# A change to a kernel

A Trainium2 kernel in Tile for eight cores. Each change is traced through the code before it is run; then its result is given, and at the end why.

## The inputs

From the reference program:

~~~python
kernel_name = 'mk_decoder_preln_d1_seqx_r8_b0f0e4'
~~~

The reference program's inputs, by name, type and shape, before any split over the cores:

~~~text
x: bfloat16 [64, 64, 128]
ctx_1024: bfloat16 [64, 64, 128]
L0_attn_Wv: bfloat16 [128, 128]
L0_attn_bv: bfloat16 [128]
L0_attn_Wo: bfloat16 [128, 128]
L0_attn_bo: bfloat16 [128]
L0_ffn_router_w: bfloat16 [7, 128]
L0_ffn_routing_bias: bfloat16 [7]
L0_ffn_sw1: bfloat16 [352, 128]
L0_ffn_sw2: bfloat16 [128, 352]
L0_ffn_sw3: bfloat16 [352, 128]
L0_ffn_ew1: bfloat16 [7, 352, 128]
L0_ffn_ew2: bfloat16 [7, 128, 352]
L0_ffn_ew3: bfloat16 [7, 352, 128]
~~~

## The kernel

This version passes the check below.

~~~python
import concourse.bass as bass
import concourse.tile as tile
from concourse import mybir
from concourse.libnrt import PhysicalAddress
from concourse.libnrt import get_dma_mask_from_physical, logical_to_physical_core_id
F32 = mybir.dt.float32
BF16 = mybir.dt.bfloat16
I32 = mybir.dt.int32
F16 = mybir.dt.float16
ACT = mybir.ActivationFunctionType
ALU = mybir.AluOpType
AX = mybir.AxisListType
ENG = mybir.EngineType
CORES = ("core_a", "core_b", "hbm")
def input_shard_spec():
    return {"x": (CORES, None, None), "ctx_1024": (CORES, None, None)}
def kernel(tc, ins, outs):
    nc = tc.nc
    with tc.sbuf_pool(name="sb", bufs=1) as sb, tc.sbuf_pool(name="fb", bufs=1) as fb, tc.psum_pool(name="ps", bufs=5) as psp, tc.psum_pool(name="pl", bufs=3) as plp, \
            nc.allow_non_contiguous_dma(reason="small weights"), nc.allow_low_precision(reason="bf16 data"):
        body(tc, nc, ins, outs, sb, fb, psp, plp)
def body(tc, nc, ins, outs, sb, fb, psp, plp):
    out = outs[0]
    I = 352
    NF = 8
    def ps(dt=F32):
        n = 512 if dt == F32 else 1024
        return psp.tile([128, n], dt, name="ps", tag="ps")
    def pl():
        return plp.tile([128, 512], F32, name="pl", tag="pl")
    xn = sb.tile([128, 4, 128], BF16, name="xn")
    x_v = ins["x"].rearrange("(c m x) q d -> c (x q) m d", c=2, m=2)
    nc.sync.dma_start(out=xn[:, 0:2, :], in_=x_v[0])
    nc.scalar.dma_start(out=xn[:, 2:4, :], in_=x_v[1])
    nc.scalar.preload_act_table_set("natural_log_exp_and_others")
    wvT = sb.tile([128, 128], BF16, name="wvT")
    nc.sync.dma_start_transpose(out=wvT[:], in_=ins["L0_attn_Wv"][:, :])
    woT = sb.tile([128, 128], BF16, name="woT")
    nc.sync.dma_start_transpose(out=woT[:], in_=ins["L0_attn_Wo"][:, :])
    ctxT = sb.tile([128, 512], BF16, name="ctxT")
    nc.sync.dma_start_transpose(out=ctxT[:], in_=ins["ctx_1024"].rearrange("b q d -> (b q) d"))
    ident = sb.tile([128, 128], BF16, name="ident")
    nc.vector.memset(ident[:], 1.0)
    mk = sb.tile([128, 4, 4], F32, name="mk")
    nc.vector.memset(mk[:], 1.0)
    nc.gpsimd.affine_select(out=ident[:], in_=ident[:], pattern=[[-1, 128]], base=0, channel_multiplier=1,
                            compare_op=ALU.is_equal, fill=0.0)
    nc.gpsimd.affine_select(out=mk[:], in_=mk[:], pattern=[[-32, 4], [-8, 4]], base=0, channel_multiplier=1,
                            compare_op=ALU.is_ge, fill=0.0)
    nc.gpsimd.affine_select(out=mk[:], in_=mk[:], pattern=[[32, 4], [8, 4]], base=7, channel_multiplier=-1,
                            compare_op=ALU.is_ge, fill=0.0)
    ones = sb.tile([1, 128], BF16, name="ones")
    nc.vector.memset(ones[:], 1.0)
    eps = sb.tile([128, 1], F32, name="eps")
    nc.vector.memset(eps[:], 1e-5)
    vbd = [sb.tile([128, 4, 16, 2, 9], BF16, name="vbd%d" % a) for a in range(2)]
    for a in range(2):
        nc.vector.memset(vbd[a][:], 0.0)
        for b2 in range(2):
            nc.vector.memset(vbd[a][64 * b2:64 * b2 + 64, :, :, b2, 8:9], 1.0)
    mask = sb.tile([128, 4], F32, name="mask")
    nc.vector.tensor_reduce(out=mask[:], in_=mk[:].rearrange("p g j -> p j g"), axis=AX.X, op=ALU.add)
    bv = sb.tile([128, 1], BF16, name="bv")
    nc.gpsimd.dma_start(out=bv[:], in_=ins["L0_attn_bv"].rearrange("(p o) -> p o", o=1))
    bvr = sb.tile([1, 128], BF16, name="bvr")
    nc.gpsimd.dma_start(out=bvr[:], in_=ins["L0_attn_bv"].rearrange("(o p) -> o p", o=1))
    xr = sb.tile([128, 2, 2, 128], BF16, name="xr")
    for c in range(2):
        for gh in range(2):
            for gp in range(2):
                q0 = 32 * gh + 16 * gp
                nc.gpsimd.dma_start(out=xr[64 * gp:64 * gp + 64, c, gh, :], in_=ins["x"][4 * c:4 * c + 4, q0:q0 + 16, :])
    wo_s = nc.dram_tensor("wo_s", [8, 16, 128], BF16)
    nc.gpsimd.dma_start(out=wo_s.rearrange("d l e -> l d e"), in_=woT[:])
    bo = sb.tile([128, 128], BF16, name="bo")
    nc.gpsimd.dma_start(out=bo[:], in_=ins["L0_attn_bo"].rearrange("(o p) -> o p", o=1).broadcast_to([128, 128]))
    cs = sb.tile([128, 4, 128], BF16, name="cs")
    c_v = ins["ctx_1024"].rearrange("(c m x) q d -> c m q x d", c=2, m=2)
    for c in range(2):
        for m in range(2):
            nc.gpsimd.dma_start(out=cs[64 * m:64 * m + 64, 2 * c:2 * c + 2, :], in_=c_v[c, m])
    wor = sb.tile([128, 16, 128], BF16, name="wor")
    nc.gpsimd.dma_start(out=wor[:].rearrange("p l e -> p (l e)"),
                      in_=wo_s.rearrange("d l e -> d (l e)").unsqueeze(0).broadcast_to([16, 8, 2048]))
    rwT = sb.tile([128, 7], BF16, name="rwT")
    nc.gpsimd.dma_start(out=rwT[:], in_=ins["L0_ffn_router_w"].rearrange("e c -> c e"))
    rb = sb.tile([128, 7], BF16, name="rb")
    nc.gpsimd.dma_start(out=rb[:], in_=ins["L0_ffn_routing_bias"].rearrange("(o e) -> o e", o=1).broadcast_to([128, 7]))
    CAP = 160
    NS = 7 * CAP
    iota = sb.tile([128, NS], F16, name="iota")
    nc.gpsimd.iota(iota[:], pattern=[[1, NS]], base=0, channel_multiplier=0, allow_small_or_imprecise_dtypes=True)
    pidx = sb.tile([128, 9], F32, name="pidx")
    nc.gpsimd.iota(pidx[:, 0:7], pattern=[[CAP, 7]], base=0, channel_multiplier=1, allow_small_or_imprecise_dtypes=True)
    for e in range(8):
        nc.gpsimd.iota(pidx[32 * (e % 4):32 * (e % 4) + 32, 7 + e // 4:8 + e // 4], pattern=[[0, 1]],
                       base=CAP * e + 128 if e < 7 else -64, channel_multiplier=1, allow_small_or_imprecise_dtypes=True)
    erow = sb.tile([1, 4, 7], BF16, name="erow")
    nc.gpsimd.iota(erow[:], pattern=[[0, 4], [CAP, 7]], base=0, channel_multiplier=0, allow_small_or_imprecise_dtypes=True)
    wrow = sb.tile([128, 7], F32, name="wrow")
    nc.gpsimd.iota(wrow[:], pattern=[[1, 7]], base=0, channel_multiplier=0, allow_small_or_imprecise_dtypes=True)
    nc.gpsimd.tensor_scalar(out=wrow[:], in0=wrow[:], scalar1=2.0 ** -21, scalar2=1.0, op0=ALU.mult, op1=ALU.add)
    rev = sb.tile([128, 7], F32, name="rev")
    nc.gpsimd.iota(rev[:], pattern=[[-1, 7]], base=7, channel_multiplier=0, allow_small_or_imprecise_dtypes=True)
    ltri = sb.tile([128, 128], BF16, name="ltri")
    nc.gpsimd.memset(ltri[:], 1.0)
    nc.gpsimd.affine_select(out=ltri[:], in_=ltri[:], pattern=[[1, 128]], base=-1, channel_multiplier=-1, compare_op=ALU.is_ge, fill=0.0)
    zrow = sb.tile([1, 512], BF16, name="zrow")
    nc.gpsimd.memset(zrow[:], 0.0)
    onesb = sb.tile([128, 128], BF16, name="onesb")
    nc.gpsimd.memset(onesb[:], 1.0)
    onesh = sb.tile([128, 128], F16, name="onesh")
    nc.gpsimd.memset(onesh[:], 1.0)
    identh = sb.tile([128, 128], F16, name="identh")
    nc.gpsimd.tensor_copy(out=identh[:], in_=ident[:])
    xres = sb.tile([128, 2, 2, 128], F32, name="xres")
    nc.gpsimd.tensor_tensor(out=xres[:], in0=xr[:], in1=bo[:].unsqueeze(1).unsqueeze(1).broadcast_to([128, 2, 2, 128]), op=ALU.add)
    for b2 in range(2):
        s = slice(64 * b2, 64 * b2 + 64)
        nc.gpsimd.tensor_copy(out=vbd[1][s, :, :, b2, 0:8], in_=cs[s].rearrange("p r (h d) -> p r h d", d=8))
    perm = sb.tile([128, 2, 2, 128], BF16, name="perm")
    nc.gpsimd.memset(perm[:], 0.0)
    iv = ident[:].rearrange("p (g m x r) -> p m x g r", g=2, m=2, x=2)
    for gh in range(2):
        for m in range(2):
            nc.gpsimd.tensor_copy(out=perm[:, gh, m].rearrange("p (x h g r) -> p h x g r", x=2, h=2, g=2)[:, gh], in_=iv[:, m])
    w1T = sb.tile([128, NF * I], BF16, name="w1T")
    w3T = sb.tile([128, NF * I], BF16, name="w3T")
    w2T = sb.tile([128, 3, NF, 128], BF16, name="w2T")
    ew1 = ins["L0_ffn_ew1"].rearrange("e i c -> (e i) c")
    ew3 = ins["L0_ffn_ew3"].rearrange("e i c -> (e i) c")
    ew2 = ins["L0_ffn_ew2"].rearrange("e c i -> (e c) i")
    T = nc.sync.dma_start_transpose
    T(out=w1T[:, 7 * I:], in_=ins["L0_ffn_sw1"][:, :])
    T(out=w3T[:, 7 * I:], in_=ins["L0_ffn_sw3"][:, :])
    T(out=w2T[:, 0:2, 7, :], in_=ins["L0_ffn_sw2"][:, 0:256])
    T(out=w2T[:, 2, 7, :], in_=ins["L0_ffn_sw2"][:, 224:352])
    T(out=w1T[:, :7 * I], in_=ew1)
    T(out=w3T[:, :7 * I], in_=ew3)
    T(out=w2T[:, 0:2, 0:7, :].rearrange("p k e c -> p k (e c)"), in_=ew2[:, 0:256])
    T(out=w2T[:, 2, 0:7, :].rearrange("p e c -> p (e c)"), in_=ew2[:, 224:352])
    def layernorm(xin, nt, tag):
        st = sb.tile([128, nt, 6], F32, name="st" + tag)
        mv = sb.tile([128, nt, 2], F32, name="mv" + tag)
        for i in range(nt):
            nc.vector.bn_stats(out=st[:, i, :], in_=xin[:, i, :])
        for i in range(nt):
            nc.vector.bn_aggr(out=mv[:, i, :], in_=st[:, i, :])
        lg = sb.tile([128, nt], F32, name="lg" + tag)
        rs = sb.tile([128, nt], F32, name="rs" + tag)
        nc.scalar.activation(out=lg[:], in_=mv[:, :, 1], func=ACT.Ln, bias=eps[:])
        nc.scalar.activation(out=rs[:], in_=lg[:], func=ACT.Exp, scale=-0.5)
        xl = sb.tile([128, nt, 128], BF16, name="xl" + tag)
        for i in range(nt):
            nc.vector.tensor_scalar(out=xl[:, i, :], in0=xin[:, i, :], scalar1=mv[:, i, 0:1], scalar2=rs[:, i:i + 1],
                                    op0=ALU.subtract, op1=ALU.mult)
        return xl
    def transposes(xl, nt):
        tp = ps(BF16)
        for i in range(nt):
            nc.tensor.transpose(tp[:, 128 * i:128 * i + 128], xl[:, i, :], ident[:])
        return tp
    rds = sb.tile([128, 4, 16, 2], F32, name="rds")
    def safe_scores(kT, k0, qm, c, tag):
        es = [sb.tile([128, 2, 4, 64], BF16, name="E%s%d%d" % (tag, c, g)) for g in range(4)]
        mx = sb.tile([128, 4, 2], F32, name="mx%s%d" % (tag, c))
        df = sb.tile([128, 4, 2, 64], F32, name="df%s%d" % (tag, c))
        pe = sb.tile([128, 4, 128], BF16, name="pe%s%d" % (tag, c))
        for g in range(4):
            r = slice(32 * g, 32 * g + 32)
            S = ps()
            Sv = S[:].rearrange("p (j m k) -> p j m k", j=4, m=2)
            for j in range(4):
                for m in range(2):
                    for X in range(2):
                        nc.tensor.matmul(Sv[64 * X:64 * X + 64, j, m, :], lhsT=qm[r, j, 2 * m + X, :], rhs=kT[r, k0(m, X):k0(m, X) + 64],
                                         start=True, stop=True)
            nc.vector.tensor_reduce(out=mx[:], in_=Sv, axis=AX.X, op=ALU.max)
            nc.vector.tensor_tensor(out=df[:], in0=Sv, in1=mx[:].unsqueeze(3).broadcast_to([128, 4, 2, 64]), op=ALU.subtract)
            nc.scalar.activation(out=pe[:], in_=df[:].rearrange("p j m k -> p j (m k)"), func=ACT.Exp, scale=8 ** -0.5)
            tp = ps(BF16)
            for j in range(4):
                nc.tensor.transpose(tp[:, 128 * j:128 * j + 128], pe[:, j, :], ident[:])
            for X in range(2):
                nc.vector.tensor_copy(out=es[g][:, X], in_=tp[:, 0:512].rearrange("p (j x q) -> p x j q", j=4, x=2)[:, X])
        return es
    def scores(kT, k0, qm, c, tag):
        S = [ps() for g in range(4)]
        for X in range(2):
            for m in range(2):
                for g in range(4):
                    r = slice(32 * g, 32 * g + 32)
                    nc.tensor.matmul(S[g][64 * m:64 * m + 64, 256 * X:256 * X + 256].rearrange("p (j q) -> p j q", j=4),
                                     lhsT=kT[r, k0(m, X):k0(m, X) + 64],
                                     rhs=qm[r, :, 2 * m + X, :], start=True, stop=True)
        es = []
        for g in range(4):
            e = sb.tile([128, 2, 4, 64], BF16, name="E%s%d%d" % (tag, c, g))
            nc.scalar.activation(out=e[:].rearrange("p a b c -> p (a b c)"), in_=S[g][:], func=ACT.Exp, scale=8 ** -0.5)
            es.append(e)
        return es
    def pv(es, v, c, tag, dt):
        O = ps()
        Ov = O[:, 0:288].rearrange("p (h b d) -> p h b d", h=16, b=2)
        for g in range(4):
            for j in range(4):
                for X in range(2):
                    nc.tensor.matmul(Ov[64 * X:64 * X + 64, 4 * g + j].rearrange("p b d -> p (b d)"), lhsT=es[g][:, X, j, :],
                                     rhs=v[:, 2 * c + X, 4 * g + j].rearrange("p b d -> p (b d)"), start=True, stop=True)
        rd = rds[:, 2 * (tag == "b") + c]
        nc.vector.reciprocal(out=rd, in_=Ov[:, :, :, 8])
        on = sb.tile([128, 2, 128], dt, name="on%s%d" % (tag, c))
        nc.vector.tensor_tensor(out=on[:].rearrange("p b (h d) -> p h b d", d=8), in0=Ov[:, :, :, 0:8],
                                in1=rd.unsqueeze(3).broadcast_to([128, 16, 2, 8]), op=ALU.mult)
        return on
    bvf = sb.tile([128, 1], F32, name="bvf")
    qkv = []
    for c in range(2):
        xl1 = layernorm(xn[:, 2 * c:2 * c + 2, :], 2, "a%d" % c)
        tp = transposes(xl1, 2)
        xlT = sb.tile([128, 256], BF16, name="xlT%d" % c)
        nc.scalar.copy(out=xlT[:], in_=tp[:, 0:256])
        if c == 0:
            nc.vector.tensor_copy(out=bvf[:], in_=bv[:])
        pp = ps()
        nc.tensor.matmul(pp[:, 0:256], lhsT=wvT[:], rhs=xlT[:], start=True, stop=True)
        pT = sb.tile([128, 256], BF16, name="pT%d" % c)
        nc.scalar.activation(out=pT[:], in_=pp[:, 0:256], func=ACT.Identity, bias=bvf[:])
        pm = sb.tile([128, 4, 4, 64], BF16, name="pm%d" % c)
        for j in range(4):
            nc.vector.tensor_scalar(out=pm[:, j].rearrange("p x q -> p (x q)"), in0=pT[:], scalar1=mask[:, j:j + 1], scalar2=None, op0=ALU.mult)
        qkv.append((xlT, pT, pm))
    x1 = [None] * 2
    x2 = [None] * 2
    xl3s = [None] * 2
    xl3T = sb.tile([128, 512], BF16, name="xl3T")
    last_pool = []
    def layer(c, scores):
        xlT, pT, pm = qkv[c]
        es1 = scores(pT, lambda m, X: 128 * m + 64 * X, pm, c, "a")
        vp = ps()
        for X in range(2):
            o = vp[:, 128 * X:128 * X + 128]
            for m in range(2):
                k0 = 128 * m + 64 * X
                nc.tensor.matmul(o[64 * m:64 * m + 64], lhsT=xlT[:, k0:k0 + 64], rhs=wvT[:], start=True, stop=False)
                nc.tensor.matmul(o[64 * m:64 * m + 64], lhsT=ones[:, 0:64], rhs=bvr[:], start=False, stop=True)
        for m in range(2):
            s = slice(64 * m, 64 * m + 64)
            nc.vector.tensor_copy(out=vbd[0][s, 2 * c:2 * c + 2, :, m, 0:8], in_=vp[s, 0:256].rearrange("p (r h d) -> p r h d", r=2, d=8))
        yield
        on = pv(es1, vbd[0], c, "a", BF16)
        yield
        tps = [transposes(on, 2) for i in range(2)]
        oTs = [sb.tile([128, 10, 4, 4, 4], BF16, name="oTv%d" % c), sb.tile([128, 6, 4, 4, 4], BF16, name="oTs%d" % c)]
        tl = [tp[:, 0:256].rearrange("p (z l) -> p l z", l=16) for tp in tps]
        for y in range(4):
            nc.vector.tensor_tensor(out=oTs[0][:, :, y], in0=tl[0][:, 0:10, 4 * y:4 * y + 4].unsqueeze(2).broadcast_to([128, 10, 4, 4]),
                                    in1=mask[:].unsqueeze(1).unsqueeze(3).broadcast_to([128, 10, 4, 4]), op=ALU.mult)
        for j in range(4):
            nc.scalar.mul(out=oTs[1][:, :, :, j, :], in_=tl[1][:, 10:16].rearrange("p l (y q) -> p l y q", y=4), mul=mask[:, j:j + 1])
        yield
        A = [ps() for g in range(2)]
        for l in range(16):
            for g in range(4):
                r = slice(32 * g, 32 * g + 32)
                p0 = 64 * (g % 2)
                nc.tensor.matmul(A[g // 2][p0:p0 + 64, 0:128], lhsT=oTs[l // 10][r, l % 10].rearrange("p y j q -> p (y j q)"), rhs=wor[r, l, :],
                                 start=l == 0, stop=l == 15)
        x1[c] = sb.tile([128, 2, 128], F32, name="x1%d" % c)
        for gh in range(2):
            nc.vector.tensor_tensor(out=x1[c][:, gh, :], in0=A[gh][:, 0:128], in1=xres[:, c, gh, :], op=ALU.add)
        yield
        xl2 = layernorm(x1[c], 2, "b%d" % c)
        yield
        tps = [transposes(xl2, 2) for i in range(2)]
        qm = sb.tile([128, 4, 4, 64], BF16, name="qm%d" % c)
        for j in (0, 2, 1, 3):
            o = qm[:, j].rearrange("p x (h r) -> p h x r", h=4)
            i = tps[j // 2][:, 0:256].rearrange("p (h x r) -> p h x r", h=4, x=4)
            if j > 1:
                nc.scalar.mul(out=o, in_=i, mul=mask[:, j:j + 1])
            else:
                nc.vector.tensor_scalar(out=o, in0=i, scalar1=mask[:, j:j + 1], scalar2=None, op0=ALU.mult)
        es2 = (scores(ctxT, lambda m, X: 64 * (4 * c + 2 * m + X), qm, c, "b"))
        yield
        hl = [sb.tile([128, 2, 128], BF16, name="hl%d%d" % (c, i)) for i in range(2)]
        nc.gpsimd.tensor_copy(out=hl[0][:], in_=x1[c][:])
        last_pool[:] = [nc.gpsimd.tensor_tensor(out=hl[1][:], in0=x1[c][:], in1=hl[0][:], op=ALU.subtract)]
        xp = pl()
        for m in range(2):
            for i in range(4):
                nc.tensor.matmul(xp[:, 128 * m:128 * m + 128], lhsT=perm[:, i % 2, m, :], rhs=hl[i // 2][:, i % 2, :], start=i == 0, stop=i == 3)
        yield
        on = pv(es2, vbd[1], c, "b", F32)
        x2[c] = sb.tile([128, 2, 128], F32, name="x2%d" % c)
        nc.vector.tensor_tensor(out=x2[c][:], in0=xp[:, 0:256].rearrange("p (m d) -> p m d", m=2), in1=on[:], op=ALU.add)
        yield
        xl3 = layernorm(x2[c], 2, "c%d" % c)
        xl3s[c] = xl3
        tp = transposes(xl3, 2)
        nc.vector.tensor_copy(out=xl3T[:, 256 * c:256 * c + 256], in_=tp[:, 0:256])
    pmax = sb.tile([128, 4], F32, name="pmax")
    oh = sb.tile([128, 4, 7], BF16, name="oh")
    def router():
        lg = sb.tile([128, 4, 7], F32, name="lgt")
        pr_ = sb.tile([128, 4, 7], F32, name="probs")
        eq = sb.tile([128, 4, 7], F32, name="eq")
        fst = sb.tile([128, 4], F32, name="fst")
        lp = ps()
        for i in range(4):
            nc.tensor.matmul(lp[:, 7 * i:7 * i + 7], lhsT=xl3T[:, 128 * i:128 * i + 128], rhs=rwT[:], start=True, stop=True)
        nc.vector.tensor_tensor(out=lg[:], in0=lp[:, 0:28].rearrange("p (t e) -> p t e", t=4),
                                in1=rb[:].unsqueeze(1).broadcast_to([128, 4, 7]), op=ALU.add)
        nc.vector.tensor_scalar(out=lg[:], in0=lg[:], scalar1=50.0, scalar2=-50.0, op0=ALU.min, op1=ALU.max)
        nc.scalar.activation(out=pr_[:], in_=lg[:], func=ACT.Tanh, scale=0.5)
        nc.vector.tensor_scalar(out=pr_[:], in0=pr_[:], scalar1=0.5, scalar2=0.5, op0=ALU.mult, op1=ALU.add)
        nc.vector.tensor_reduce(out=pmax[:], in_=pr_[:], axis=AX.X, op=ALU.max)
        nc.vector.tensor_tensor(out=eq[:], in0=pr_[:], in1=pmax[:].unsqueeze(2).broadcast_to([128, 4, 7]), op=ALU.is_equal)
        nc.vector.tensor_tensor(out=eq[:], in0=eq[:], in1=rev[:].unsqueeze(1).broadcast_to([128, 4, 7]), op=ALU.mult)
        nc.vector.tensor_reduce(out=fst[:], in_=eq[:], axis=AX.X, op=ALU.max)
        nc.vector.tensor_tensor(out=oh[:], in0=eq[:], in1=fst[:].unsqueeze(2).broadcast_to([128, 4, 7]), op=ALU.is_equal)
    xg = sb.tile([128, NS], BF16, name="xg")
    slot = sb.tile([128, 4], F32, name="slot")
    dmin = sb.tile([128, 4], F32, name="dmin")
    dg = sb.tile([128, 4, 128], F16, name="dg")
    pms = []
    xgps = []
    def dispatch(c):
        lp = ps()
        for i in range(2):
            o = lp[:, 7 * i:7 * i + 7]
            nc.tensor.matmul(o, lhsT=xl3T[:, 256 * c + 128 * i:256 * c + 128 * i + 128], rhs=rwT[:], start=True, stop=False)
            nc.tensor.matmul(o, lhsT=ones[:], rhs=rb[0:1, :], start=False, stop=True)
        z = sb.tile([128, 2, 7], F32, name="z%d" % c)
        nc.vector.tensor_scalar(out=z[:], in0=lp[:, 0:14].rearrange("p (t e) -> p t e", t=2), scalar1=50.0, scalar2=-50.0,
                                op0=ALU.min, op1=ALU.max)
        d = sb.tile([128, 2, 7], F32, name="d%d" % c)
        nc.scalar.activation(out=d[:], in_=z[:], func=ACT.Exp, scale=-1.0)
        nc.vector.scalar_tensor_tensor(out=d[:], in0=d[:], scalar=1.0, in1=wrow[:].unsqueeze(1).broadcast_to([128, 2, 7]),
                                       op0=ALU.add, op1=ALU.mult)
        dm = dmin[:, 2 * c:2 * c + 2]
        nc.vector.tensor_reduce(out=dm, in_=d[:], axis=AX.X, op=ALU.min)
        ohc = oh[:, 2 * c:2 * c + 2, :]
        nc.vector.tensor_tensor(out=ohc, in0=d[:], in1=dm.unsqueeze(2).broadcast_to([128, 2, 7]), op=ALU.is_equal)
        cum = ps()
        cv = cum[:, 0:14].rearrange("p (t e) -> p t e", t=2)
        nc.tensor.matmul(cv, lhsT=ones[:], rhs=erow[:, 0:2, :], start=True, stop=False)
        for t in range(2 * c):
            nc.tensor.matmul(cv, lhsT=onesb[:], rhs=oh[:, t:t + 1, :].broadcast_to([128, 2, 7]), start=False, stop=False)
        nc.tensor.matmul(cv[:, 1:2], lhsT=onesb[:], rhs=oh[:, 2 * c:2 * c + 1, :], start=False, stop=False)
        nc.tensor.matmul(cv, lhsT=ltri[:], rhs=ohc, start=False, stop=True)
        sl = sb.tile([128, 2, 7], F32, name="sl%d" % c)
        nc.vector.tensor_tensor(out=sl[:], in0=cv, in1=ohc, op=ALU.mult)
        nc.vector.tensor_reduce(out=slot[:, 2 * c:2 * c + 2], in_=sl[:], axis=AX.X, op=ALU.add)
        yield
        for t in (2 * c, 2 * c + 1):
            p_ = sb.tile([128, NS], BF16, name="pm_%d" % t)
            nc.vector.tensor_scalar(out=p_[:], in0=iota[:], scalar1=slot[:, t:t + 1], scalar2=None, op0=ALU.is_equal)
            pms.append(p_)
        yield
        for i in range(2):
            if c == 0:
                xgps.append(pl())
            for t in (2 * c, 2 * c + 1):
                nc.tensor.matmul(xgps[i][:], lhsT=xl3s[c][:, t % 2, :], rhs=pms[t][:, 512 * i:512 * i + 512], start=t == 0, stop=t == 3)
        yield
        for t in (2 * c, 2 * c + 1):
            nc.scalar.mul(out=dg[:, t, :], in_=identh[:], mul=slot[:, t:t + 1])
    chunks = [layer(0, scores), layer(1, scores)]
    routes = [dispatch(0), dispatch(1)]
    for c in (0, 1, 0, 1, 0, 1, 0, 1, 0, 0, 1, 1, 0, 1, 0, 1, 0):
        next(chunks[c], 0)
    next(routes[0])
    assert next(chunks[1], 0) == 0
    next(routes[0])
    next(routes[1])
    next(routes[0])
    pool_mark = last_pool[0].ins.name
    nc.gpsimd.memset(w2T[0:32, 2, :, :], 0.0)
    tc.keep_in_program_order(nc.scalar.preload_act_table_set("silu_and_others"))
    hs = []
    for k in range(3):
        k0 = 7 * I + (0, 128, 224)[k]
        h1 = ps()
        h3 = ps()
        nc.tensor.matmul(h1[:], lhsT=w1T[:, k0:k0 + 128], rhs=xl3T[:], start=True, stop=True)
        nc.tensor.matmul(h3[:], lhsT=w3T[:, k0:k0 + 128], rhs=xl3T[:], start=True, stop=True)
        s = sb.tile([128, 512], BF16, name="s%d" % k)
        nc.scalar.activation(out=s[:], in_=h1[:], func=ACT.Silu)
        hs.append((s, h3))
    gsh = []
    def shared_g():
        s, h3 = hs[len(gsh)]
        g = sb.tile([128, 512], BF16, name="g%d" % len(gsh))
        nc.vector.tensor_tensor(out=g[:], in0=s[:], in1=h3[:], op=ALU.mult)
        gsh.append(g)
    for g in routes:
        next(g, 0)
    shared_g()
    for _ in routes[1]:
        pass
    nc.scalar.copy(out=xg[:, 0:512], in_=xgps[0][:])
    shared_g()
    nc.scalar.copy(out=xg[:, 512:1024], in_=xgps[1][:])
    shared_g()
    xgp = ps()
    for t in range(4):
        nc.tensor.matmul(xgp[:, 0:NS - 1024], lhsT=xl3s[t // 2][:, t % 2, :], rhs=pms[t][:, 1024:NS], start=t == 0, stop=t == 3)
    nc.scalar.copy(out=xg[:, 1024:NS], in_=xgp[:, 0:NS - 1024])
    ysb = sb.tile([128, 9, 128], BF16, name="ysb")
    nc.gpsimd.memset(ysb[96:128, 8, :], 0.0)
    yov = pl()
    ges = []
    def hidden(e):
        h1 = ps()
        h3 = ps()
        for k in range(3):
            k0 = e * I + (0, 128, 224)[k]
            nc.tensor.matmul(h1[:, CAP * k:CAP * k + CAP], lhsT=w1T[:, k0:k0 + 128], rhs=xg[:, CAP * e:CAP * e + CAP], start=True, stop=True)
        for k in range(3):
            k0 = e * I + (0, 128, 224)[k]
            nc.tensor.matmul(h3[:, CAP * k:CAP * k + CAP], lhsT=w3T[:, k0:k0 + 128], rhs=xg[:, CAP * e:CAP * e + CAP], start=True, stop=True)
        s = sb.tile([128, 3 * CAP], BF16, name="se%d" % e)
        nc.scalar.activation(out=s[:], in_=h1[:, 0:3 * CAP], func=ACT.Silu)
        g = sb.tile([128, 3, CAP], BF16, name="ge%d" % e)
        nc.vector.tensor_tensor(out=g[:].rearrange("p k n -> p (k n)"), in0=s[:], in1=h3[:, 0:3 * CAP], op=ALU.mult)
        ges.append(g)
    def down(e):
        y = ps()
        o = 32 * (e % 4)
        for k in range(3):
            nc.tensor.matmul(y[:, 0:128], lhsT=ges[e][:, k, 0:128], rhs=w2T[:, k, e, :], start=k == 0, stop=k == 2)
        for k in range(3):
            nc.tensor.matmul(yov[o:o + 32, 128 * (e // 4):128 * (e // 4) + 128], lhsT=ges[e][:, k, 128:160], rhs=w2T[:, k, e, :],
                             start=k == 0, stop=k == 2)
        nc.scalar.copy(out=ysb[:, e, :], in_=y[:, 0:128])
    srow = sb.tile([128, 512], F16, name="srow")
    pmT = sb.tile([128, 9, 512], BF16, name="pmT")
    pc = sb.tile([128, 4], F32, name="pc")
    tw = sb.tile([128, 4], F32, name="tw")
    rtw = sb.tile([128, 4], F32, name="rtw")
    csh = sb.tile([128, 4], F32, name="csh")
    pw = sb.tile([128, 4], F32, name="pw")
    acc = sb.tile([128, 4, 128], F32, name="acc")
    def slot_rows():
        srp = ps()
        nc.tensor.matmul(srp[:], lhsT=onesh[:], rhs=dg[:].rearrange("p t q -> p (t q)"), start=True, stop=True)
        nc.scalar.copy(out=srow[:], in_=srp[:])
    def back(h, eng):
        eng.tensor_scalar(out=pmT[:, h, :], in0=srow[:], scalar1=pidx[:, h:h + 1], scalar2=None, op0=ALU.is_equal)
    pfast = sb.tile([128, 4], F32, name="pfast")
    def weights(pmax):
        nc.vector.tensor_scalar(out=pc[:], in0=pmax[:], scalar1=1e-8, scalar2=1.0 - 1e-8, op0=ALU.max, op1=ALU.min)
        nc.vector.tensor_scalar(out=tw[:], in0=pc[:], scalar1=0.5, scalar2=1e-8, op0=ALU.add, op1=ALU.add)
        nc.vector.tensor_scalar(out=tw[:], in0=tw[:], scalar1=0.5, scalar2=2.0, op0=ALU.max, op1=ALU.min)
        nc.vector.reciprocal(out=rtw[:], in_=tw[:])
        nc.vector.tensor_scalar(out=csh[:], in0=rtw[:], scalar1=0.5, scalar2=None, op0=ALU.mult)
        nc.vector.tensor_tensor(out=pw[:], in0=pc[:], in1=rtw[:], op=ALU.mult)
    def sums():
        nc.vector.reciprocal(out=pfast[:], in_=dmin[:])
        weights(pfast)
        ysh = ps()
        for t in range(4):
            for k in range(3):
                nc.tensor.matmul(ysh[:, 128 * t:128 * t + 128], lhsT=gsh[k][:, 128 * t:128 * t + 128], rhs=w2T[:, k, 7, :],
                                 start=k == 0, stop=k == 2)
        for t in range(4):
            nc.vector.scalar_tensor_tensor(out=acc[:, t, :], in0=ysh[:, 128 * t:128 * t + 128], scalar=csh[:, t:t + 1],
                                           in1=x2[t // 2][:, t % 2, :], op0=ALU.mult, op1=ALU.add)
    ok = sb.tile([128, 128], F32, name="ok")
    okm = sb.tile([128, 1], F32, name="okm")
    okb = sb.tile([128, 1], BF16, name="okb")
    bad = sb.tile([1, 1], I32, name="bad")
    def check():
        rv = rds[:].rearrange("p a h m -> p (a h m)")
        nc.gpsimd.tensor_scalar(out=ok[:], in0=rv, scalar1=1e-30, scalar2=None, op0=ALU.is_gt)
        ok2 = sb.tile([128, 128], F32, name="ok2")
        nc.gpsimd.tensor_scalar(out=ok2[:], in0=rv, scalar1=1e30, scalar2=None, op0=ALU.is_lt)
        nc.gpsimd.tensor_tensor(out=ok[:], in0=ok[:], in1=ok2[:], op=ALU.mult)
        cnt = ps()
        for t in range(4):
            nc.tensor.matmul(cnt[:, 0:7], lhsT=onesb[:], rhs=oh[:, t, :], start=t == 0, stop=t == 3)
        cmx = sb.tile([128, 1], F32, name="cmx")
        nc.vector.tensor_reduce(out=cmx[:], in_=cnt[:, 0:7], axis=AX.X, op=ALU.max)
        csm = sb.tile([128, 1], F32, name="csm")
        nc.vector.tensor_reduce(out=csm[:], in_=cnt[:, 0:7], axis=AX.X, op=ALU.add)
        nc.vector.tensor_scalar(out=csm[:], in0=csm[:], scalar1=512.0, scalar2=None, op0=ALU.is_equal)
        nc.vector.tensor_reduce(out=okm[:], in_=ok[:], axis=AX.X, op=ALU.min)
        nc.vector.scalar_tensor_tensor(out=okb[:], in0=cmx[:], scalar=float(CAP), in1=okm[:], op0=ALU.is_le, op1=ALU.mult)
        nc.vector.tensor_tensor(out=okb[:], in0=okb[:], in1=csm[:], op=ALU.mult)
        tot = ps()
        nc.tensor.matmul(tot[0:1, 0:1], lhsT=okb[:], rhs=onesb[:, 0:1], start=True, stop=True)
        nc.vector.tensor_scalar(out=bad[:], in0=tot[0:1, 0:1], scalar1=-1.0, scalar2=128.0, op0=ALU.mult, op1=ALU.add)
    hidden(0)
    slot_rows()
    back(7, nc.gpsimd)
    back(8, nc.gpsimd)
    hidden(1)
    down(0)
    hidden(2)
    down(1)
    back(0, nc.vector)
    back(1, nc.vector)
    sums()
    check()
    for e in range(3, 7):
        hidden(e)
        down(e - 1)
        back(e - 1, nc.vector)
    back(6, nc.vector)
    down(6)
    nc.vector.tensor_copy(out=ysb[:, 7, :], in_=yov[:, 0:128])
    nc.vector.tensor_copy(out=ysb[0:96, 8, :], in_=yov[0:96, 128:256])
    yr = pl()
    nc.tensor.matmul(yr[:], lhsT=zrow[:, 0:128], rhs=zrow[:], start=True, stop=False)
    for h in range(9):
        for t in range(4):
            nc.tensor.matmul(yr[:, 128 * t:128 * t + 128], lhsT=pmT[:, h, 128 * t:128 * t + 128], rhs=ysb[:, h, :], start=False, stop=h == 8 and t == 3)
    mine = sb.tile([128, 4, 128], BF16, name="mine")
    for t in range(4):
        nc.vector.scalar_tensor_tensor(out=mine[:, t, :], in0=yr[:, 128 * t:128 * t + 128], scalar=pw[:, t:t + 1], in1=acc[:, t, :],
                                       op0=ALU.mult, op1=ALU.add)
    flag = nc.values_load(bad[:], min_val=0, max_val=128)
    with tc.If(flag > 0, preferred_fallthrough_block=False):
        sb = fb
        chunks = [layer(c, safe_scores) for c in range(2)]
        for g in chunks:
            for _ in g:
                pass
        acc = sb.tile([128, 4, 128], F32, name="acc")
        wts = sb.tile([128, 8, 4], F32, name="wts")
        router()
        weights(pmax)
        nc.vector.tensor_copy(out=wts[:, 7, :], in_=csh[:])
        nc.vector.tensor_tensor(out=wts[:, 0:7, :].rearrange("p e t -> p t e"), in0=oh[:], in1=pw[:].unsqueeze(2).broadcast_to([128, 4, 7]), op=ALU.mult)
        s = sb.tile([128, 512], BF16, name="s")
        g3 = sb.tile([128, 3, 512], BF16, name="g3")
        for c in range(2):
            nc.vector.tensor_copy(out=acc[:, 2 * c:2 * c + 2, :], in_=x2[c][:])
        for f in range(8):
            for k in range(3):
                k0 = f * I + (0, 128, 224)[k]
                h1 = ps()
                h3 = ps()
                nc.tensor.matmul(h1[:], lhsT=w1T[:, k0:k0 + 128], rhs=xl3T[:], start=True, stop=True)
                nc.tensor.matmul(h3[:], lhsT=w3T[:, k0:k0 + 128], rhs=xl3T[:], start=True, stop=True)
                nc.scalar.activation(out=s[:], in_=h1[:], func=ACT.Silu)
                nc.vector.tensor_tensor(out=g3[:, k, :], in0=s[:], in1=h3[:], op=ALU.mult)
            y = ps()
            for t in range(4):
                for k in range(3):
                    nc.tensor.matmul(y[:, 128 * t:128 * t + 128], lhsT=g3[:, k, 128 * t:128 * t + 128], rhs=w2T[:, k, f, :],
                                     start=k == 0, stop=k == 2)
            for t in range(4):
                nc.vector.scalar_tensor_tensor(out=acc[:, t, :], in0=y[:, 128 * t:128 * t + 128], scalar=wts[:, f, t:t + 1],
                                               in1=acc[:, t, :], op0=ALU.mult, op1=ALU.add)
        nc.vector.tensor_copy(out=mine[:], in_=acc[:])
    recv = nc.dram_tensor("recv", [8, 512, 128], BF16)
    o_d = out.rearrange("(r t x) q d -> r (x q) t d", r=8, t=4)
    o_a = out.rearrange("(r b) q d -> r (b q) d", r=8)
    with tc.collective(replica_groups=[list(range(8))], shared_outs=[recv[:, :, :]], sems=1) as cc:
        for sig in cc.barrier_signals:
            tc.add_manual_dep(sig, pool_mark, mybir.DependencyInfo(mybir.DependencyClass.NoSync, mybir.DependencyReason.DATA),
                              reason="set-up first")
        for arm in tc.SwitchCoreId([ENG.Pool, ENG.SP], n=128):
            rank = arm.logical % 8
            base = arm.logical - rank
            if rank:
                dst = PhysicalAddress.from_phys(logical_to_physical_core_id(base, arm.node_id_4))
                mask_ = get_dma_mask_from_physical(arm.pa.phys, dst.phys)
                cc.remote_dma(recv[rank].rearrange("(t p) d -> p t d", t=4), mine[:], remote_sem=cc.sems[0],
                              pid=dst.pnc, routing_id=dst.rid, dma_engine_mask=mask_)
            else:
                n = 0
                for r in range(1, 8):
                    src = logical_to_physical_core_id(base + r, arm.node_id_4)
                    n += bin(get_dma_mask_from_physical(src, arm.pa.phys)).count("1")
                nc.sync.dma_start(out=o_d[0], in_=mine[:])
                cc.wait_entry_barrier(synchronizes=[recv[:, :, :]])
                cc.wait_inc(cc.sems[0], n, acquire=[recv[:, :, :]])
                nc.sync.dma_start(out=o_a[1:5], in_=recv[1:5])
                nc.sync.dma_start(out=o_a[5:8], in_=recv[5:8])
~~~

## The check

Each version is built for the chip and then run in the instruction-level simulator with its race detector on. The run must end, and the outputs must be finite and agree with the reference within bounds. A version can fail by a data race, a semaphore race, a deadlock, NaN or inf, wrong values, a read of memory that it has not written, or a refusal by the build. The simulator fills memory that was never written with NaN and refuses most reads of bytes that still belong to an earlier tile. Tile gives a tile its slot at its first write; tiles of one tag take their slots in the order in which the code first writes them, while other ready work may be reordered; a deadlock over slots is found when the kernel is built. The race detector takes semaphore waits and drains, with what follows from them, as order. Queue order serves between TensorE's matmuls and transposes, except in the row-tile case below; on another engine it does not order a compute instruction's write after an earlier compute instruction's read, whatever the distance. It also counts as data races, when nothing orders them, two engines on one PSUM bank and 32-partition quadrant, reads included; two matmuls from different row tiles of one tiling mode into one bank and quadrant; and two Pool instructions in which different Q7 cores both read or both write the same 16 partitions, the cores being counted from each operand's start partition. A wait on an engine's compute instruction covers its earlier compute instructions. Most reads of SBUF or PSUM bytes last written under another tensor's name are refused, padding included.

## Change 1, to the kernel above

~~~diff
--- before.py
+++ after.py
@@ -86,6 +86,17 @@
     nc.gpsimd.dma_start(out=rwT[:], in_=ins["L0_ffn_router_w"].rearrange("e c -> c e"))
     rb = sb.tile([128, 7], BF16, name="rb")
     nc.gpsimd.dma_start(out=rb[:], in_=ins["L0_ffn_routing_bias"].rearrange("(o e) -> o e", o=1).broadcast_to([128, 7]))
+    xres = sb.tile([128, 2, 2, 128], F32, name="xres")
+    nc.gpsimd.tensor_tensor(out=xres[:], in0=xr[:], in1=bo[:].unsqueeze(1).unsqueeze(1).broadcast_to([128, 2, 2, 128]), op=ALU.add)
+    for b2 in range(2):
+        s = slice(64 * b2, 64 * b2 + 64)
+        nc.gpsimd.tensor_copy(out=vbd[1][s, :, :, b2, 0:8], in_=cs[s].rearrange("p r (h d) -> p r h d", d=8))
+    perm = sb.tile([128, 2, 2, 128], BF16, name="perm")
+    nc.gpsimd.memset(perm[:], 0.0)
+    iv = ident[:].rearrange("p (g m x r) -> p m x g r", g=2, m=2, x=2)
+    for gh in range(2):
+        for m in range(2):
+            nc.gpsimd.tensor_copy(out=perm[:, gh, m].rearrange("p (x h g r) -> p h x g r", x=2, h=2, g=2)[:, gh], in_=iv[:, m])
     CAP = 160
     NS = 7 * CAP
     iota = sb.tile([128, NS], F16, name="iota")
@@ -105,25 +116,12 @@
     ltri = sb.tile([128, 128], BF16, name="ltri")
     nc.gpsimd.memset(ltri[:], 1.0)
     nc.gpsimd.affine_select(out=ltri[:], in_=ltri[:], pattern=[[1, 128]], base=-1, channel_multiplier=-1, compare_op=ALU.is_ge, fill=0.0)
-    zrow = sb.tile([1, 512], BF16, name="zrow")
-    nc.gpsimd.memset(zrow[:], 0.0)
     onesb = sb.tile([128, 128], BF16, name="onesb")
     nc.gpsimd.memset(onesb[:], 1.0)
     onesh = sb.tile([128, 128], F16, name="onesh")
     nc.gpsimd.memset(onesh[:], 1.0)
     identh = sb.tile([128, 128], F16, name="identh")
     nc.gpsimd.tensor_copy(out=identh[:], in_=ident[:])
-    xres = sb.tile([128, 2, 2, 128], F32, name="xres")
-    nc.gpsimd.tensor_tensor(out=xres[:], in0=xr[:], in1=bo[:].unsqueeze(1).unsqueeze(1).broadcast_to([128, 2, 2, 128]), op=ALU.add)
-    for b2 in range(2):
-        s = slice(64 * b2, 64 * b2 + 64)
-        nc.gpsimd.tensor_copy(out=vbd[1][s, :, :, b2, 0:8], in_=cs[s].rearrange("p r (h d) -> p r h d", d=8))
-    perm = sb.tile([128, 2, 2, 128], BF16, name="perm")
-    nc.gpsimd.memset(perm[:], 0.0)
-    iv = ident[:].rearrange("p (g m x r) -> p m x g r", g=2, m=2, x=2)
-    for gh in range(2):
-        for m in range(2):
-            nc.gpsimd.tensor_copy(out=perm[:, gh, m].rearrange("p (x h g r) -> p h x g r", x=2, h=2, g=2)[:, gh], in_=iv[:, m])
     w1T = sb.tile([128, NF * I], BF16, name="w1T")
     w3T = sb.tile([128, NF * I], BF16, name="w3T")
     w2T = sb.tile([128, 3, NF, 128], BF16, name="w2T")
@@ -146,10 +144,13 @@
             nc.vector.bn_stats(out=st[:, i, :], in_=xin[:, i, :])
         for i in range(nt):
             nc.vector.bn_aggr(out=mv[:, i, :], in_=st[:, i, :])
-        lg = sb.tile([128, nt], F32, name="lg" + tag)
         rs = sb.tile([128, nt], F32, name="rs" + tag)
-        nc.scalar.activation(out=lg[:], in_=mv[:, :, 1], func=ACT.Ln, bias=eps[:])
-        nc.scalar.activation(out=rs[:], in_=lg[:], func=ACT.Exp, scale=-0.5)
+        if tag[0] == "a":
+            lg = sb.tile([128, nt], F32, name="lg" + tag)
+            nc.scalar.activation(out=lg[:], in_=mv[:, :, 1], func=ACT.Ln, bias=eps[:])
+            nc.scalar.activation(out=rs[:], in_=lg[:], func=ACT.Exp, scale=-0.5)
+        else:
+            nc.gpsimd.tensor_scalar(out=rs[:], in0=mv[:, :, 1], scalar1=1e-5, scalar2=-0.5, op0=ALU.add, op1=ALU.pow)
         xl = sb.tile([128, nt, 128], BF16, name="xl" + tag)
         for i in range(nt):
             nc.vector.tensor_scalar(out=xl[:, i, :], in0=xin[:, i, :], scalar1=mv[:, i, 0:1], scalar2=rs[:, i:i + 1],
@@ -235,6 +236,8 @@
     xl3s = [None] * 2
     xl3T = sb.tile([128, 512], BF16, name="xl3T")
     last_pool = []
+    def after(ins, name):
+        tc.add_manual_dep(ins, name, mybir.DependencyInfo(mybir.DependencyClass.NoSync, mybir.DependencyReason.DATA), reason="order")
     def layer(c, scores):
         xlT, pT, pm = qkv[c]
         es1 = scores(pT, lambda m, X: 128 * m + 64 * X, pm, c, "a")
@@ -270,23 +273,23 @@
         x1[c] = sb.tile([128, 2, 128], F32, name="x1%d" % c)
         for gh in range(2):
             nc.vector.tensor_tensor(out=x1[c][:, gh, :], in0=A[gh][:, 0:128], in1=xres[:, c, gh, :], op=ALU.add)
+        hl = [sb.tile([128, 2, 128], BF16, name="hl%d%d" % (c, i)) for i in range(2)]
+        nc.gpsimd.tensor_copy(out=hl[0][:], in_=x1[c][:])
+        last_pool[:] = [nc.gpsimd.tensor_tensor(out=hl[1][:], in0=x1[c][:], in1=hl[0][:], op=ALU.subtract)]
         yield
         xl2 = layernorm(x1[c], 2, "b%d" % c)
         yield
-        tps = [transposes(xl2, 2) for i in range(2)]
+        tps = [transposes(xl2, 2) for i in range(2 - c)]
         qm = sb.tile([128, 4, 4, 64], BF16, name="qm%d" % c)
         for j in (0, 2, 1, 3):
             o = qm[:, j].rearrange("p x (h r) -> p h x r", h=4)
-            i = tps[j // 2][:, 0:256].rearrange("p (h x r) -> p h x r", h=4, x=4)
-            if j > 1:
+            i = tps[(j // 2) * (c == 0)][:, 0:256].rearrange("p (h x r) -> p h x r", h=4, x=4)
+            if j > 1 and c == 0:
                 nc.scalar.mul(out=o, in_=i, mul=mask[:, j:j + 1])
             else:
                 nc.vector.tensor_scalar(out=o, in0=i, scalar1=mask[:, j:j + 1], scalar2=None, op0=ALU.mult)
         es2 = (scores(ctxT, lambda m, X: 64 * (4 * c + 2 * m + X), qm, c, "b"))
         yield
-        hl = [sb.tile([128, 2, 128], BF16, name="hl%d%d" % (c, i)) for i in range(2)]
-        nc.gpsimd.tensor_copy(out=hl[0][:], in_=x1[c][:])
-        last_pool[:] = [nc.gpsimd.tensor_tensor(out=hl[1][:], in0=x1[c][:], in1=hl[0][:], op=ALU.subtract)]
         xp = pl()
         for m in range(2):
             for i in range(4):
@@ -326,6 +329,9 @@
     dg = sb.tile([128, 4, 128], F16, name="dg")
     pms = []
     xgps = []
+    cums = []
+    cmx = sb.tile([128, 1], F32, name="cmx")
+    csm = sb.tile([128, 1], F32, name="csm")
     def dispatch(c):
         lp = ps()
         for i in range(2):
@@ -349,7 +355,10 @@
         for t in range(2 * c):
             nc.tensor.matmul(cv, lhsT=onesb[:], rhs=oh[:, t:t + 1, :].broadcast_to([128, 2, 7]), start=False, stop=False)
         nc.tensor.matmul(cv[:, 1:2], lhsT=onesb[:], rhs=oh[:, 2 * c:2 * c + 1, :], start=False, stop=False)
-        nc.tensor.matmul(cv, lhsT=ltri[:], rhs=ohc, start=False, stop=True)
+        cums.append(nc.tensor.matmul(cv, lhsT=ltri[:], rhs=ohc, start=False, stop=True).ins.name)
+        if c == 1:
+            for t in range(4):
+                nc.tensor.matmul(cum[:, 64:71], lhsT=onesb[:], rhs=oh[:, t, :], start=t == 0, stop=t == 3)
         sl = sb.tile([128, 2, 7], F32, name="sl%d" % c)
         nc.vector.tensor_tensor(out=sl[:], in0=cv, in1=ohc, op=ALU.mult)
         nc.vector.tensor_reduce(out=slot[:, 2 * c:2 * c + 2], in_=sl[:], axis=AX.X, op=ALU.add)
@@ -358,12 +367,15 @@
             p_ = sb.tile([128, NS], BF16, name="pm_%d" % t)
             nc.vector.tensor_scalar(out=p_[:], in0=iota[:], scalar1=slot[:, t:t + 1], scalar2=None, op0=ALU.is_equal)
             pms.append(p_)
+        if c == 1:
+            nc.vector.tensor_reduce(out=cmx[:], in_=cum[:, 64:71], axis=AX.X, op=ALU.max)
+            nc.vector.tensor_reduce(out=csm[:], in_=cum[:, 64:71], axis=AX.X, op=ALU.add)
         yield
         for i in range(2):
             if c == 0:
                 xgps.append(pl())
             for t in (2 * c, 2 * c + 1):
-                nc.tensor.matmul(xgps[i][:], lhsT=xl3s[c][:, t % 2, :], rhs=pms[t][:, 512 * i:512 * i + 512], start=t == 0, stop=t == 3)
+                after(nc.tensor.matmul(xgps[i][:], lhsT=xl3s[c][:, t % 2, :], rhs=pms[t][:, 512 * i:512 * i + 512], start=t == 0, stop=t == 3).ins, cums[1])
         yield
         for t in (2 * c, 2 * c + 1):
             nc.scalar.mul(out=dg[:, t, :], in_=identh[:], mul=slot[:, t:t + 1])
@@ -377,14 +389,18 @@
     next(routes[1])
     next(routes[0])
     pool_mark = last_pool[0].ins.name
-    nc.gpsimd.memset(w2T[0:32, 2, :, :], 0.0)
+    after(nc.gpsimd.memset(w2T[0:32, 2, :, :], 0.0).ins, pool_mark)
+    zrow = sb.tile([1, 512], BF16, name="zrow")
+    nc.gpsimd.memset(zrow[:], 0.0)
     tc.keep_in_program_order(nc.scalar.preload_act_table_set("silu_and_others"))
     hs = []
     for k in range(3):
         k0 = 7 * I + (0, 128, 224)[k]
         h1 = ps()
         h3 = ps()
-        nc.tensor.matmul(h1[:], lhsT=w1T[:, k0:k0 + 128], rhs=xl3T[:], start=True, stop=True)
+        hm = nc.tensor.matmul(h1[:], lhsT=w1T[:, k0:k0 + 128], rhs=xl3T[:], start=True, stop=True)
+        if k == 2:
+            after(hm.ins, cums[1])
         nc.tensor.matmul(h3[:], lhsT=w3T[:, k0:k0 + 128], rhs=xl3T[:], start=True, stop=True)
         s = sb.tile([128, 512], BF16, name="s%d" % k)
         nc.scalar.activation(out=s[:], in_=h1[:], func=ACT.Silu)
@@ -428,13 +444,16 @@
         ges.append(g)
     def down(e):
         y = ps()
-        o = 32 * (e % 4)
         for k in range(3):
             nc.tensor.matmul(y[:, 0:128], lhsT=ges[e][:, k, 0:128], rhs=w2T[:, k, e, :], start=k == 0, stop=k == 2)
+        nc.scalar.copy(out=ysb[:, e, :], in_=y[:, 0:128])
+    def overflow(i, n):
         for k in range(3):
-            nc.tensor.matmul(yov[o:o + 32, 128 * (e // 4):128 * (e // 4) + 128], lhsT=ges[e][:, k, 128:160], rhs=w2T[:, k, e, :],
-                             start=k == 0, stop=k == 2)
-        nc.scalar.copy(out=ysb[:, e, :], in_=y[:, 0:128])
+            for e in range(4 * i, 4 * i + n):
+                o = 32 * (e % 4)
+                nc.tensor.matmul(yov[o:o + 32, 128 * i:128 * i + 128], lhsT=ges[e][:, k, 128:160], rhs=w2T[:, k, e, :],
+                                 start=k == 0, stop=k == 2)
+        nc.vector.tensor_copy(out=ysb[0:32 * n, 7 + i, :], in_=yov[0:32 * n, 128 * i:128 * i + 128])
     srow = sb.tile([128, 512], F16, name="srow")
     pmT = sb.tile([128, 9, 512], BF16, name="pmT")
     pc = sb.tile([128, 4], F32, name="pc")
@@ -448,7 +467,7 @@
         nc.tensor.matmul(srp[:], lhsT=onesh[:], rhs=dg[:].rearrange("p t q -> p (t q)"), start=True, stop=True)
         nc.scalar.copy(out=srow[:], in_=srp[:])
     def back(h, eng):
-        eng.tensor_scalar(out=pmT[:, h, :], in0=srow[:], scalar1=pidx[:, h:h + 1], scalar2=None, op0=ALU.is_equal)
+        return eng.tensor_scalar(out=pmT[:, h, :], in0=srow[:], scalar1=pidx[:, h:h + 1], scalar2=None, op0=ALU.is_equal).ins.name
     pfast = sb.tile([128, 4], F32, name="pfast")
     def weights(pmax):
         nc.vector.tensor_scalar(out=pc[:], in0=pmax[:], scalar1=1e-8, scalar2=1.0 - 1e-8, op0=ALU.max, op1=ALU.min)
@@ -460,31 +479,23 @@
     def sums():
         nc.vector.reciprocal(out=pfast[:], in_=dmin[:])
         weights(pfast)
-        ysh = ps()
+    def shared_down():
+        ysh = pl()
         for t in range(4):
             for k in range(3):
                 nc.tensor.matmul(ysh[:, 128 * t:128 * t + 128], lhsT=gsh[k][:, 128 * t:128 * t + 128], rhs=w2T[:, k, 7, :],
                                  start=k == 0, stop=k == 2)
+        return ysh
+    def shared_add(ysh):
         for t in range(4):
             nc.vector.scalar_tensor_tensor(out=acc[:, t, :], in0=ysh[:, 128 * t:128 * t + 128], scalar=csh[:, t:t + 1],
                                            in1=x2[t // 2][:, t % 2, :], op0=ALU.mult, op1=ALU.add)
     ok = sb.tile([128, 128], F32, name="ok")
+    ok2 = sb.tile([128, 128], F32, name="ok2")
     okm = sb.tile([128, 1], F32, name="okm")
     okb = sb.tile([128, 1], BF16, name="okb")
     bad = sb.tile([1, 1], I32, name="bad")
     def check():
-        rv = rds[:].rearrange("p a h m -> p (a h m)")
-        nc.gpsimd.tensor_scalar(out=ok[:], in0=rv, scalar1=1e-30, scalar2=None, op0=ALU.is_gt)
-        ok2 = sb.tile([128, 128], F32, name="ok2")
-        nc.gpsimd.tensor_scalar(out=ok2[:], in0=rv, scalar1=1e30, scalar2=None, op0=ALU.is_lt)
-        nc.gpsimd.tensor_tensor(out=ok[:], in0=ok[:], in1=ok2[:], op=ALU.mult)
-        cnt = ps()
-        for t in range(4):
-            nc.tensor.matmul(cnt[:, 0:7], lhsT=onesb[:], rhs=oh[:, t, :], start=t == 0, stop=t == 3)
-        cmx = sb.tile([128, 1], F32, name="cmx")
-        nc.vector.tensor_reduce(out=cmx[:], in_=cnt[:, 0:7], axis=AX.X, op=ALU.max)
-        csm = sb.tile([128, 1], F32, name="csm")
-        nc.vector.tensor_reduce(out=csm[:], in_=cnt[:, 0:7], axis=AX.X, op=ALU.add)
         nc.vector.tensor_scalar(out=csm[:], in0=csm[:], scalar1=512.0, scalar2=None, op0=ALU.is_equal)
         nc.vector.tensor_reduce(out=okm[:], in_=ok[:], axis=AX.X, op=ALU.min)
         nc.vector.scalar_tensor_tensor(out=okb[:], in0=cmx[:], scalar=float(CAP), in1=okm[:], op0=ALU.is_le, op1=ALU.mult)
@@ -495,23 +506,37 @@
     hidden(0)
     slot_rows()
     back(7, nc.gpsimd)
-    back(8, nc.gpsimd)
+    b8 = back(8, nc.gpsimd)
+    rv = rds[:].rearrange("p a h m -> p (a h m)")
+    after(nc.gpsimd.tensor_scalar(out=ok[:], in0=rv, scalar1=1e-30, scalar2=None, op0=ALU.is_gt).ins, b8)
+    after(nc.gpsimd.tensor_scalar(out=ok2[:], in0=rv, scalar1=1e30, scalar2=None, op0=ALU.is_lt).ins, b8)
+    nc.gpsimd.tensor_tensor(out=ok[:], in0=ok[:], in1=ok2[:], op=ALU.mult)
     hidden(1)
     down(0)
+    ysh = shared_down()
+    back(0, nc.vector)
     hidden(2)
     down(1)
-    back(0, nc.vector)
+    sums()
+    shared_add(ysh)
     back(1, nc.vector)
-    sums()
+    hidden(3)
+    down(2)
+    back(2, nc.vector)
+    hidden(4)
+    down(3)
+    back(3, nc.vector)
+    overflow(0, 4)
+    hidden(5)
+    down(4)
+    back(4, nc.vector)
     check()
-    for e in range(3, 7):
-        hidden(e)
-        down(e - 1)
-        back(e - 1, nc.vector)
+    hidden(6)
+    down(5)
+    back(5, nc.vector)
     back(6, nc.vector)
+    overflow(1, 3)
     down(6)
-    nc.vector.tensor_copy(out=ysb[:, 7, :], in_=yov[:, 0:128])
-    nc.vector.tensor_copy(out=ysb[0:96, 8, :], in_=yov[0:96, 128:256])
     yr = pl()
     nc.tensor.matmul(yr[:], lhsT=zrow[:, 0:128], rhs=zrow[:], start=True, stop=False)
     for h in range(9):
~~~

### Trace

1. The diff by hunk, without judgement.
   - Set-up: `xres`, the `vbd[1]` copies and `perm` move ahead of `iota`; the `zrow` memset moves to after the `w2T` memset.
   - `layernorm`: for tags "b*" and "c*", Ln and Exp become one Pool `tensor_scalar` (add, pow); "a*" is unchanged.
   - `after` helper: a NoSync manual dependency.
   - `layer`: `hl` moves one stage earlier; for c = 1 one transposed PSUM tile instead of two, and only VectorE builds `qm`.
   - `dispatch`: counts go into `cum[:, 64:71]`; `cmx` and `csm` are reduced there; `xgps` matmuls and one shared matmul are tied to `cums[1]`.
   - `down` loses its `yov` part, which becomes `overflow(i, n)`; `ysh` moves from tag `ps` (5 slots) to `pl` (3 slots).
   - `check` is split; the final call order is rewritten.

2. Moved set-up. `xres` reads `xr` and `bo`; their loads stand above the new place, as do the four `cs` loads and the `vbd` memsets. `ident` is complete after its `affine_select`. Does Pool stall on something it has not yet issued? The awaited loads are Pool DMAs issued earlier in the same code, so no circle forms. The two `vbd[1]` copies start at partitions 0 and 64 and touch 0–63 and 64–127; no other Pool instruction writes `vbd[1]`. `zrow` is first read by the first `yr` matmul, far below its memset.

3. Pool pow. `in0=mv[:, :, 1]` is SBUF fp32 written by `bn_aggr`, the scalars are immediates and `rs` is SBUF, so there is no PSUM operand on Pool. (var + 1e-5)^(-0.5) equals exp(-0.5·ln(var + 1e-5)). The Trainium skill does not say whether Pool has pow; nothing printed refuses it. `lg` is used only inside its branch.

4. `hl` moved. It reads `x1[c]`, written by the two adds directly above. `xp` reads `hl` two stages later. The yield count is unchanged, so the list of `next` calls still lands as before, including `assert next(chunks[1], 0) == 0`. `pool_mark` is c = 1's subtract, since c = 1 runs that stage last. `after(memset w2T, pool_mark)` points backwards and the subtract needs no `w2T`: no cycle.

5. `qm` for c = 1. `range(2 - c)` gives one tile; the index `(j // 2) * (c == 0)` is 0 for every j. For j = 2, 3 the ScalarE branch is skipped, so VectorE alone reads that bank. For c = 0 the indices 0 and 1 and both engines are as before. The fallback calls the same code with c = 0 and 1.

6. Is `cums[1]` defined at its first use? The calls are `next(routes[0])` (append index 0), `next(chunks[1], 0)`, `next(routes[0])` (pms 0, 1), `next(routes[1])` (append index 1), `next(routes[0])` (reads `cums[1]`). It exists. The tied matmuls come later in code than their target and the target does not read `xgps` or `h1`, so the edges close no cycle. They are order-only, but no data passes along them, so nothing needed is lost.

7. Counts in `cum`. For c = 1, `cv` is columns 0:14 and the counts are columns 64:71 of one 2 KiB bank, all four quadrants. The count's t = 0 matmul has `start=True`; by the Trainium skill's PSUM page that clears the bits of the whole bank in those quadrants. It needs only `oh[:, 0]`, ready since dispatch(0), whereas `cv`'s last matmul waits for `ohc`. Can the scheduler lift it into `cv`'s open group, making the next `cv` matmul overwrite instead of add? Dependencies within a PSUM tensor are kept per bank, and two TensorE instructions on one bank get queue order, so t = 0 stays behind `stop=True`. The earlier `xp` groups have the same shape: group m = 0 waits for `hl[1]` while m = 1's start needs only `hl[0]`. Once `cv` is complete, clearing bits does not change its data. In the count group t = 1..3 add: 4 matmuls, sum 512. VectorE's read of `cv` stands after the count matmuls and is serialized with them by bank.

8. Slots of tag `ps`. `cum` (c = 1) is now held until `csm`, which is written after the `hs` loop. Count: `cum`, h1_0, h3_0, h1_1, h3_1 fill 5 slots. Silu 0 frees h1_0 for h1_2, Silu 1 frees h1_1 for h3_2. Held then: `cum`, h3_0, h3_1, h1_2, h3_2, that is 5, and Silu 2 frees another. `cmx` and `csm` wait on no newer `ps` tile, and `shared_g` frees the h3 tiles. The next tile, `xgp`, comes after these releases. No circle.

9. Slots of tag `pl`. First writes in order: xp0, xp1, xgps0, xgps1, `ysh`, `yov`, `yr`. `yov` is named before `ysh`, but its first write is in `overflow(0, 4)`, after `shared_down`. xgps1 takes xp0's slot, `ysh` xp1's, `yov` xgps0's and `yr` a released one. xgps releases are the two `nc.scalar.copy` into `xg`, which do not need `ysh`. `shared_add` needs `csh` from `sums`, written just above it. This closes.

10. `overflow`. Trip i = 0, n = 4: for k = 0, e = 0..3 start four groups at partitions 0, 32, 64, 96; k = 1 adds; k = 2 stops. Four groups are open in one bank, but in different quadrants, and clearing goes by bank and quadrant, so they do not disturb each other. K = 128 for all, so they are column tiles, not row tiles. `ges[0..3]` exist after `hidden(3)`. Then `ysb[0:128, 7]` is copied. Trip i = 1, n = 3: e = 4, 5, 6 at 0, 32, 64, columns 128:256, after `hidden(6)`; their starts clear bits only, and columns 0:128 were already copied, with the bank rule ordering read before write. `ysb[0:96, 8]` is copied and 96:128 comes from the memset. All nine `ysb` rows are written before `yr`.

11. `check`. `ok` and `ok2` are filled by Pool from `rds`, all four pieces of which were written in `pv` before; `rds` is SBUF. `okm`, `okb` and `tot` follow in code. `csm` and `cmx` are outer tiles and `check` assigns neither name, so the closure reads them properly. `b8` is a name because `back` now returns `.ins.name`; `after` takes it. Inside the `If`, `router` and `weights` are untouched, and the rebinding of `sb` to `fb` also covers `rs`.

12. Backs: 7, 8 on Pool, then 0 to 6 each once before `yr`. Downs 0 to 6 each once, every `hidden(e)` before its `down(e)`. `acc` is written by `shared_add` before `mine`.

13. Weighing. The riskiest new access is `start=True` on `cum[:, 64:71]` beside `cv`; the per-bank queue order for TensorE closes it, and `xp` relies on the same order. The longer life of `cum` fits the 5 slots. The remaining uncertainty is Pool's pow. The forecast is a pass.

Verdict before the run: it passes the check (chance of passing: 82 in 100).

### Result

The version was refused by the build.

~~~text
AssertionError: tensor_scalar on nc.gpsimd: op0=add and op1=pow must each be one of bypass, add, subtract, mult, max, min, is_equal, is_gt, is_ge, is_le, is_lt, the Pool engine's TENSOR_SCALAR op set (neuron-cc: NCC_IXCG966 "Instruction engine check failed (Pool)"; a bit-vector op pair is a Vector-engine-only form there, NCC_IBIR766). not_equal and the bit-vector ops run on nc.vector.tensor_scalar; divide, pow, mod and abs_max on neither engine's tensor_scalar
~~~

## Trying a fix

The message names `tensor_scalar on nc.gpsimd`, `op0=add` and `op1=pow`. `add` is in its list for Pool, `pow` is not. Only the new `else` branch of `layernorm` forms that pair; `tag[0] == "a"` skips it, so tags "b0", "b1", "c0" and "c1" reach it. Step 3 checked memory, dtype and algebra, but took Pool's `pow` as allowed. The message also excludes `pow` and `divide` from VectorE's `tensor_scalar`, so moving the line cannot cure it. The repair must supply (var + 1e-5)^(-0.5) with operations the kernel already builds: `Ln` with bias `eps`, then `Exp` with scale -0.5, for every tag. Only this branch is withdrawn. The other Pool `tensor_scalar` lines use `mult`, `add`, `is_equal`, `is_gt` and `is_lt`, all listed.

~~~diff
--- before.py
+++ after.py
@@ -146,10 +146,7 @@
             nc.vector.bn_aggr(out=mv[:, i, :], in_=st[:, i, :])
         rs = sb.tile([128, nt], F32, name="rs" + tag)
-        if tag[0] == "a":
-            lg = sb.tile([128, nt], F32, name="lg" + tag)
-            nc.scalar.activation(out=lg[:], in_=mv[:, :, 1], func=ACT.Ln, bias=eps[:])
-            nc.scalar.activation(out=rs[:], in_=lg[:], func=ACT.Exp, scale=-0.5)
-        else:
-            nc.gpsimd.tensor_scalar(out=rs[:], in0=mv[:, :, 1], scalar1=1e-5, scalar2=-0.5, op0=ALU.add, op1=ALU.pow)
+        lg = sb.tile([128, nt], F32, name="lg" + tag)
+        nc.scalar.activation(out=lg[:], in_=mv[:, :, 1], func=ACT.Ln, bias=eps[:])
+        nc.scalar.activation(out=rs[:], in_=lg[:], func=ACT.Exp, scale=-0.5)
         xl = sb.tile([128, nt, 128], BF16, name="xl" + tag)
         for i in range(nt):
~~~

No `pow` remains, and the `Ln`/`Exp` pair is the one the passing kernel used for all layer norms. The four restored `lg` tiles hold two fp32 values per partition each, as before. What the refusal may have hidden is the rest of the change, in it the longer life of `cum` in five `ps` slots, seven outer `pl` first writes in three slots, and the order edges to `cums[1]`, `b8` and `pool_mark`. Recounted, each closes, so a pass is likely. Chance of passing: 85 in 100.

The patched version passed the check.

The run confirms that the patched version builds and passes; it was not run on a chip. The patch cures the fault for the check and gives up moving the inverse-square-root step of tags "b" and "c" from ScalarE to Pool. It tests the change's remaining hunks only together. The forecast's "four restored `lg` tiles" counts only the outer `layer` calls; the fallback's `layer` calls make four more. The code shows no other place to mend.

## Why change 1 failed

The rule comes from the message: `op0` and `op1` of a Pool `tensor_scalar` must each be in a fixed list, whatever the shapes, memory or ordering. Before the change these lines were protected because `layernorm` used ScalarE's `ACT.Ln` and `ACT.Exp` for every tag, and no Pool `tensor_scalar` had an operation outside that list.

On a chip. The build refuses this version, so no program exists and nothing reaches a chip.

The trace in hindsight. Step 3 went wrong. It reached the deciding line, then wrote "nothing printed refuses it" and went on, so an operation was accepted on the absence of a rule. Step 13 still named Pool's pow as the remaining uncertainty, yet the forecast was a pass.

The printed code gave a warning: its other Pool `tensor_scalar` calls use `mult`, `add`, `is_equal`, `is_gt` and `is_lt`, and its inverse square root was Ln followed by Exp. The warning is no proof; the operation list itself stands only in the message.

In step 7 the `xp` groups do have the shape described, but they are a precedent and no proof. What keeps the start of the count group behind `cv` is TensorE queue order, and the patched version keeps those count lines.

Steps 1 and 4 miscount the move of `hl`. It crosses three `yield` lines, so it moves three stages earlier, not one, and `xp` reads `hl` three stages later, not two. The refusal does not turn on this.

To carry over. When a change moves arithmetic to `nc.gpsimd.tensor_scalar`, check `op0` and `op1` each against the operations Pool accepts; `pow` is refused there, and by the message on VectorE's `tensor_scalar` too.
